# A change to a kernel

A Trainium2 kernel in raw Bass. Each change is traced through the code before it is run; then its result is given, and at the end why.

## The inputs

From the reference program:

~~~python
kernel_name = 'mk_adaln_d1_jaxref_r8_cd9d0f'
~~~

The reference program's inputs, by name, type and shape:

~~~text
L0_attn_x: float32 [1, 1024, 256]
L0_attn_W_to_kv: float32 [64, 256]
L0_attn_W_compress: float32 [32, 64]
L0_attn_ln_gamma: float32 [32]
L0_attn_ln_beta: float32 [32]
L0_attn_W_q_comp: float32 [32, 32]
L0_attn_W_kv_comp: float32 [64, 32]
L0_attn_W_comp2lat: float32 [64, 32]
L0_attn_W_out_res: float32 [256, 64]
L0_attn_b_out_res: float32 [256]
L0_ffn_gate_W_packed: int32 [2048, 128]
L0_ffn_gate_scales: float32 [2048, 8]
L0_ffn_up_W_packed: int32 [2048, 128]
L0_ffn_up_scales: float32 [2048, 8]
L0_ffn_down_W_packed: int32 [256, 1024]
L0_ffn_down_scales: float32 [256, 64]
L0_c: float32 [1, 256]
L0_wmod: float32 [256, 1536]
~~~

## The kernel

This version passes the check below. Parts that the changes do not touch are left out, as marked.

~~~python
from contextlib import ExitStack
import numpy as np
import concourse.bass as bass
from concourse import mybir
from concourse.alu_op_type import AluOpType as ALU
ACT = mybir.ActivationFunctionType
AX_X = mybir.AxisListType.X
F32 = mybir.dt.float32
F32R = mybir.dt.float32r
F16 = mybir.dt.float16
BF16 = mybir.dt.bfloat16
I32 = mybir.dt.int32
P = 128
T, D = 1024, 256
DLAT, DC = 64, 32
FF = 2048
TILES = T // P
HALF = 512
HT = HALF // P
KT = D // P
GROUPS = FF // (2 * P)
UNITS = 2 * GROUPS
WORDS = 3 * 2 * P
BLOCK = 32
REP = BLOCK // 2
EPS = 1e-5
SCALE = float(1.0 / np.sqrt(np.float32(DC)))
RSQRT_SEED = float(0x5F3759DF)
FP16_BIAS = 2.0 ** 14
C_ID, C_SELQ, C_SELK, C_MASK, C_MASKT, C_QM = 0, P, 2 * P, 3 * P, 4 * P, 5 * P
C_KM, C_OM, C_WM, C_N = C_QM + 1, C_QM + 2, C_QM + 3, C_QM + 4
A_KV, A_OUT, A_LAT, A_CMP, A_N = 0, D, 2 * D, 2 * D + 4 * DC, 2 * D + 5 * DC
QK = 3 * DC
OW = D + 2
B_QK, B_V, B_GAMMA, B_BETA, B_N = 0, 4 * DC, 5 * DC, 5 * DC + 1, 5 * DC + 2
SA, CA, GA, SB, CB, GB = range(6)
M_SA, M_CA, M_SB, M_CB, M_N = 0, 2, 4, 6, 8
RING = 3
N_LN1, N_LNC, N_LN2 = 0, 2, 4
DECODE_STEPS = 7
EARLY = 2
POOL_UNITS = 2 * (GROUPS - 1)
STEPS_AT_START = 11
H0_BLOCK = 4
H1_UNIT = 12
def build_block(nc, x, wmod, c_col, attn64, attn32, b_out, consts, rope, packed, scales, out):
    with ExitStack() as ctx:
        def sb(name, shape, dt=F32):
            return ctx.enter_context(nc.sbuf_tensor(name, shape, dt))
        def sem(name):
            return ctx.enter_context(nc.semaphore(name))
        ps = ctx.enter_context(nc.psum_tensor("ps", [P, 8, 512], F32))
        MODA_B, GA_B, WC_B, WO_B = 4, 5, 6, 7
        GATE, UP, Y = 0, 1, 2
# ... lines 55 to 68 left out
        mods = sb("mods", [P, M_N])
# ... lines 70 to 76 left out
        WOS = sb("WOS", [P, OW], F32R)
# ... lines 78 to 86 left out
        xn = sb("xn", [P, 2, HT, D])
        xnT = sb("xnT", [P, KT, HALF])
        hfull = xnT
# ... lines 90 to 94 left out
        QS = sb("QS", [P, 2, HALF], F32R)
        KS = sb("KS", [P, T], F32R)
        VS = sb("VS", [P, TILES, 2, P], F32R)
# ... lines 98 to 100 left out
        PF = sb("PF", [P, RING, HALF])
        PH = sb("PH", [P, RING, HALF], F32R)
        PL = sb("PL", [P, RING, HALF], F32R)
        o_hi = sb("o_hi", [P, HALF], F32R)
        OS = sb("OS", [P, HALF], F32R)
        H = sb("H", [P, 2, 2, 2, HALF], F32R)
        dec_a = sb("dec_a", [P, WORDS], I32)
        dec_b = sb("dec_b", [P, WORDS], I32)
        WS = sb("WS", [P, 2, 2, 2, 3, 2 * P], F32R)
# ... lines 110 to 113 left out
        IS = sb("IS", [P, 2, 2, HALF], F32R)
        ident = cst[:, C_ID:C_ID + P]
        x_in = [sem("x_in0"), sem("x_in1")]
        c_in, a64_in, a32_in, cst_in, bout_in, rope_in = sem("c_in"), sem("a64_in"), sem("a32_in"), sem("cst_in"), sem("bout_in"), sem("rope_in")
# ... lines 118 to 136 left out
        wcm_ready = sem("wcm_ready")
        wo_ready = sem("wo_ready")
        gab_ready = sem("gab_ready")
# ... lines 140 to 142 left out
        x1n_ready = sem("x1n_ready")
        x2n_ready = sem("x2n_ready")
        t1_done = sem("t1_done")
        t1_ready = sem("t1_ready")
        t2_done = sem("t2_done")
        c_done = sem("c_done")
# ... lines 149 to 160 left out
        s_done = sem("s_done")
        s_max = sem("s_max")
# ... lines 163 to 173 left out
        x1_ready = sem("x1_ready")
        h_full = sem("h_full")
        h_hi = sem("h_hi")
        h_lo = sem("h_lo")
# ... lines 178 to 186 left out
        def bank(b, n=512, p0=0, p1=P):
            return ps[p0:p1, b, 0:n]
        def wgroup(g):
            return wbuf[:, g].rearrange("p e (m n) -> p e m n", m=3)
        def pieces(h):
            return [(j, c0, min(c0 + 512, P * (HT * h + j + 1)))
                    for j in range(HT) for c0 in range(0, P * (HT * h + j + 1), 512)]
        def low_maker(k):
            pool = k >= HT and k % 2
            return p_lo[pool], len([j for j in range(k + 1) if (j >= HT and j % 2) == pool])
        def probs_low(engine, h, first, last):
            for b, k in blocks(h)[first:last]:
                c0 = first_col(h, b)
                engine.wait_ge(p_full, k + 1)
                engine.wait_ge(p_hi, k + 1)
                if k >= RING:
                    engine.wait_ge(pv_done, k - RING + 1)
                engine.tensor_tensor(PL[:, k % RING, c0:], PF[:, k % RING, c0:], PH[:, k % RING, c0:].bitcast(F32),
                                     ALU.subtract).then_inc(low_maker(k)[0], 1)
        def first_col(h, b):
            return max(0, P * (b - HT * h))
        def blocks(h):
            return [(b, b + HT * h) for b in range(HT * (h + 1))]
        def all_blocks(h):
            return sum(len(blocks(g)) for g in range(h + 1))
        def v_views(h):
            v_ps = bank(4 * h + 1, HT * DC).rearrange("p (j d) -> p j d", j=HT).unsqueeze(2).to_broadcast([P, HT, 3, DC])
            return v_ps, [VS[:, HT * h:HT * (h + 1), a, 0:QK].rearrange("p j (r d) -> p j r d", r=3) for a in range(2)]
        def inter_low(engine, n, b, later=True):
            engine.wait_ge(inter_done, n + 1)
            engine.wait_ge(i_hi, n + 1)
            if later:
                engine.wait_ge(down_done, n - 1)
            engine.tensor_tensor(IS[:, b, 1, :], inter[:, b, :], IS[:, b, 0, :].bitcast(F32),
                                 ALU.subtract).then_inc(i_lo, 1)
        def unit_banks(n):
            return (Y, Y + 1) if isinstance(n, int) and n == 1 else (GATE, UP)
        block = ctx.enter_context(nc.Block())
        @block.sync
        def _(sp):
            sp.dma_start(xres[:, 0:HT, :], x_d[:, 0:HT, :]).then_inc(x_in[0], 16)
            sp.dma_start(cst[:], consts).then_inc(cst_in, 16)
            sp.dma_start(wmod_sb[:, :, 0:2 * D], wmod_d[:, :, 0:2 * D]).then_inc(wmod_in[0], 16)
            sp.dma_start(xres[:, HT:, :], x_d[:, HT:, :]).then_inc(x_in[1], 16)
# ... lines 231 to 242 left out
        def _(act):
            act.dma_start(c_sb[:], c_col).then_inc(c_in, 16)
            act.dma_start(a64[:], attn64).then_inc(a64_in, 16)
            act.dma_start(a32[:], attn32).then_inc(a32_in, 16)
            act.dma_start(bout_sb[:], b_out.unsqueeze(0).to_broadcast([P, D])).then_inc(bout_in, 16)
            act.wait_ge(c_in, 16)
            act.activation(silu_t[:, 0, :], c_sb[:], ACT.Exp, scale=-1.0).then_inc(silu_exp, 1)
            def norm1_out(h):
                act.wait_ge(t1_done, h + 1)
                if h == 1:
                    act.wait_ge(c_done, 1)
                for k in range(KT):
                    act.activation(xnT[:, k, :], bank(4 * h + k), ACT.Copy).then_inc(t1_ready, 1)
            def qk_high(h):
                act.wait_ge(sel_done, h + 1)
                if h == 1:
                    act.wait_ge(qk_ready, 2)
                for j in range(2):
                    act.activation(qk_h[:, j, :], bank(4 * h + 2 + j), ACT.Copy).then_inc(qk_hi, 1)
            def v_high(h):
                act.wait_ge(qkv_done, h + 1)
                v_ps, (v_hi, _) = v_views(h)
                act.activation(v_hi, v_ps, ACT.Copy).then_inc(v_hi_ready, 1)
            def max_rows(h):
                act.wait_ge(m_done, h + 1)
                act.activation(QS[QK:P, h, :], bank(4 * h + 3, HALF, QK, P), ACT.Copy, scale=1.0 / DC).then_inc(m_ready, 1)
            def exps(h, first, last):
                for b, k in blocks(h)[first:last]:
                    c0 = first_col(h, b)
                    act.wait_ge(st_done, k + 1)
                    if k >= RING:
                        act.wait_ge(*low_maker(k - RING))
                        act.wait_ge(pv_done, k - RING + 1)
                    src = ps[:, 4 * h + b % 3, c0:HALF]
                    act.activation(PF[:, k % RING, c0:], src, ACT.Exp, scale=SCALE).then_inc(p_full, 1)
                    act.activation(PH[:, k % RING, c0:], src, ACT.Exp, scale=SCALE).then_inc(p_hi, 1)
            def out_high(h):
                act.wait_ge(pv_done, all_blocks(h))
                if h == 1:
                    act.wait_ge(o_ready, 1)
                act.activation(o_hi[:], bank(4 * h + 3), ACT.Copy).then_inc(o_hi_ready, 1)
            def stage_h(h, parts):
                act.wait_ge(t2_done, h + 1)
                act.wait_ge(modb_ready, 2)
                act.wait_ge(c_done, 2)
                if h == 1:
                    act.wait_ge(h_lo, 2)
                for e in parts:
                    act.activation(hfull[:, e, :], bank(4 * h + e), ACT.Identity, bias=mods[:, M_SB + e:M_SB + e + 1],
                                   scale=mods[:, M_CB + e:M_CB + e + 1]).then_inc(h_full, 1)
                for e in parts:
                    act.wait_ge(h_full, 2 * h + e + 1)
                    act.activation(H[:, h, 0, e, :], hfull[:, e, :], ACT.Copy).then_inc(h_hi, 1)
            def split_gu(G, g, static=True):
                if static and G < GROUPS:
                    act.wait_ge(dec_done, G + 1)
                if not static or G >= 2:
                    act.wait_ge(up_done, 2 * G - 2)
                par = G % 2 if static else g[1]
                src = wgroup(g if static else g[0])
                act.activation(WS[:, par, 0, :, 0:2, :], src[:, :, 0:2, :], ACT.Copy).then_inc(wgu_hi, 1)
            def split_d(G, g, static=True):
                if not static or G >= 2:
                    act.wait_ge(down_done, 2 * G - 2)
                par = G % 2 if static else g[1]
                src = wgroup(g if static else g[0])
                act.activation(WS[:, par, 0, :, 2, :], src[:, :, 2, :], ACT.Copy).then_inc(wd_hi, 1)
            def gelu(n, b, later=True):
                act.wait_ge(gate_done, n + 1)
                if later:
                    act.wait_ge(inter_done, n - 1)
                act.activation(gel[:, b, :], bank(unit_banks(n)[0]), ACT.Gelu_apprx_tanh).then_inc(gelu_done, 1)
            def inter_hi(n, b, later=True):
                act.wait_ge(inter_done, n + 1)
                if later:
                    act.wait_ge(down_done, n - 1)
                act.activation(IS[:, b, 0, :], inter[:, b, :], ACT.Copy).then_inc(i_hi, 1)
            norm1_out(0)
            v_high(0)
# ... lines 322 to 325 left out
            act.wait_ge(gb_done, 1)
            act.activation(gb_b[:], bank(WO_B, D), ACT.Copy).then_inc(gb_out, 1)
            out_high(0)
            v_high(1)
            split_gu(0, 0)
            split_d(0, 0)
            qk_high(1)
            max_rows(1)
            exps(1, 0, H0_BLOCK)
            stage_h(0, (0, 1))
            exps(1, H0_BLOCK, 2 * HT - 1)
            split_gu(1, 1)
            exps(1, 2 * HT - 1, 2 * HT)
            split_d(1, 1)
            for n in range(UNITS + 2):
                G = n // 2 + 1
                if n % 2 == 0 and G > 1:
                    split_gu(G, G % GROUPS)
                gelu(n, n % 2, n >= 2)
                if n == 0:
                    out_high(1)
                inter_hi(n, n % 2, n >= 2)
                if n % 2 and G > 1:
                    split_d(G, G % GROUPS)
                if n in (H1_UNIT, H1_UNIT + 1):
                    stage_h(1, (n - H1_UNIT,))
            with act.Fori(0, 3) as it:
                for j in range(4):
                    k = 2 + j // 2
                    if j % 2 == 0:
                        split_gu(2 * it + (GROUPS + k), (2 * it + k, k % 2), static=False)
                    n = 4 * it + (UNITS + 2 + j)
                    gelu(n, j % 2)
                    inter_hi(n, j % 2)
                    if j % 2:
                        split_d(2 * it + (GROUPS + k), (2 * it + k, k % 2), static=False)
            for n in range(2 * UNITS - 2, 2 * UNITS):
                gelu(n, n % 2)
                inter_hi(n, n % 2)
        @block.gpsimd
        def _(pool):
            pool.memset(idle[:], 0.0).then_inc(idle_ready, 1)
            for q, (dst, value) in enumerate(((power[:], -0.5), (KS[QK:P, :].bitcast(F32), 1.0),
# ... lines 369 to 371 left out
                if q:
                    pool.wait_ge(ones_ready, q)
                pool.memset(dst, value).then_inc(ones_ready, 1)
            pool.wait_ge(ones_ready, 6)
            def rsqrt(k):
                pool.wait_ge(var_ready[k], 1)
                pool.tensor_tensor(rstd[:, k, :], var[:, k, :], power[:], ALU.pow).then_inc(rstd_ready[k], 1)
            def add_bias(h):
                pool.wait_ge(gab_ready, 1)
                pool.wait_ge(x1n_ready, HT * (h + 1))
                for j in range(HT):
                    xt = xres[:, HT * h + j, :]
                    last = pool.tensor_tensor(xt, xt, gab[:], ALU.add)
                last.then_inc(xres_ready, 1)
            pool.wait_ge(a64_in, 16)
            pool.tensor_tensor(wsum[:], a64[:, A_KV:A_KV + D], a64[:, A_OUT:A_OUT + D], ALU.add).then_inc(wsum_ready, 1)
            rsqrt(N_LN1)
            pool.wait_ge(cst_in, 16)
            pool.tensor_copy(identb[:], ident).then_inc(bf_ready, 1)
            pool.tensor_copy(maskb[:].rearrange("p m n -> p (m n)"), cst[:, C_MASK:C_MASK + 2 * P]).then_inc(bf_ready, 1)
            rsqrt(N_LN1 + 1)
# ... lines 393 to 396 left out
            def low_gu(G, par, g):
                pool.wait_ge(wgu_hi, G + 1)
                pool.tensor_tensor(WS[:, par, 1, :, 0:2, :], wgroup(g)[:, :, 0:2, :],
                                   WS[:, par, 0, :, 0:2, :].bitcast(F32), ALU.subtract).then_inc(wgu_lo, 1)
            def low_d(G, par, g):
                pool.wait_ge(wd_hi, G + 1)
                pool.tensor_tensor(WS[:, par, 1, :, 2, :], wgroup(g)[:, :, 2, :],
                                   WS[:, par, 0, :, 2, :].bitcast(F32), ALU.subtract).then_inc(wd_lo, 1)
# ... lines 405 to 411 left out
            for n in range(POOL_UNITS):
                G = n // 2 + 1
# ... lines 414 to 425 left out
        def _(dve):
            steps = [0]
            def link(ins):
                steps[0] += 1
                ins.then_inc(chain, 1)
                dve.wait_ge(chain, steps[0])
            def layer_stats(h, k):
                tiles = range(HT * h, HT * (h + 1))
                for i in tiles:
                    dve.bn_stats(stats[:, i, :], xres[:, i, :]).then_inc(chain, 1)
                    steps[0] += 1
                dve.wait_ge(chain, steps[0])
                for i in tiles:
                    dve.bn_aggr(mv[:, i, :], stats[:, i, :]).then_inc(chain, 1)
                    steps[0] += 1
                dve.wait_ge(chain, steps[0])
                dve.tensor_scalar(var[:, k, :], mv[:, HT * h:HT * (h + 1), 1], EPS, None, ALU.add).then_inc(var_ready[k], 1)
            def stats1(h):
                dve.wait_ge(x_in[h], 16)
                layer_stats(h, N_LN1 + h)
            def norm1(h):
                dve.wait_ge(rstd_ready[N_LN1 + h], 1)
                for j in range(HT):
                    i = HT * h + j
                    dve.tensor_scalar(xn[:, h, j, :], xres[:, i, :], mv[:, i, 0:1], rstd[:, N_LN1 + h, j:j + 1],
                                      ALU.subtract, ALU.mult).then_inc(x1n_ready, 1)
            def stats2(h):
                dve.wait_ge(x1_ready, HT * (h + 1))
                layer_stats(h, N_LN2 + h)
            def norm2(h, tiles):
                dve.wait_ge(rstd_ready[N_LN2 + h], 1)
                for j in tiles:
                    i = HT * h + j
                    dve.tensor_scalar(xn[:, h, j, :].rearrange("p (e k) -> p e k", e=2),
                                      xres[:, i, :].rearrange("p (k e) -> p e k", e=2),
                                      mv[:, i, 0:1], rstd[:, N_LN2 + h, j:j + 1],
                                      ALU.subtract, ALU.mult).then_inc(x2n_ready, 1)
            def compress(h):
                dve.wait_ge(c_done, h + 1)
                link(dve.tensor_tensor(cc[:, h], bank(4 * h + 2, HT * DC).rearrange("p (j d) -> p j d", j=HT),
                                       cbias[:].unsqueeze(1).to_broadcast([P, HT, DC]), ALU.add))
                link(dve.tensor_tensor(csq[:, h], cc[:, h], cc[:, h], ALU.mult))
                link(dve.tensor_reduce(var[:, N_LNC + h, :], csq[:, h], AX_X, ALU.add))
                dve.tensor_scalar(var[:, N_LNC + h, :], var[:, N_LNC + h, :], 1.0 / DC, EPS,
                                  ALU.mult, ALU.add).then_inc(var_ready[N_LNC + h], 1)
            def normc(h):
                dve.wait_ge(rstd_ready[N_LNC + h], 1)
                dve.tensor_tensor(csq[:, h], cc[:, h], rstd[:, N_LNC + h, :].unsqueeze(2).to_broadcast([P, HT, DC]),
                                  ALU.mult).then_inc(chat_ready, 1)
            def gamma_beta(h):
                dve.wait_ge(cht_done, h + 1)
                dve.wait_ge(a32_in, 16)
                if h == 1:
                    dve.wait_ge(qkv_done, 1)
                dve.tensor_scalar(chT[:], bank(4 * h + 3, HALF, 0, DC), a32[:, B_GAMMA:B_GAMMA + 1],
                                  a32[:, B_BETA:B_BETA + 1], ALU.mult, ALU.add).then_inc(cht_ready, 1)
            def rotate(h):
                dve.wait_ge(qk_done, h + 1)
                dve.wait_ge(rope_in, 16)
                if h == 1:
                    dve.wait_ge(sel_done, 1)
                dve.tensor_tensor(prod[:], bank(4 * h), rope_sb[:, HALF * h:HALF * (h + 1)], ALU.mult).then_inc(prod_ready, 1)
            def split_v(h):
                v_ps, (v_hi, v_lo) = v_views(h)
                dve.wait_ge(v_hi_ready, h + 1)
                dve.tensor_tensor(v_lo, v_ps, v_hi.bitcast(F32), ALU.subtract).then_inc(v_ready, 1)
            def split_qk(h):
                dst = (QS[0:QK, h, :], KS[0:QK, HALF * h:HALF * (h + 1)])
                for j in range(2):
                    dve.wait_ge(qk_hi, 2 * h + j + 1)
                    dve.scalar_tensor_tensor(dst[j], qk_h[0:QK, j, :].bitcast(F32), cst[0:QK, C_QM + j:C_QM + j + 1],
                                             bank(4 * h + 2 + j, HALF, 0, QK), ALU.mult, ALU.add).then_inc(qk_ready, 1)
            def row_max(h, first, last):
                base = len(pieces(0)) * h
                for q in range(first, last):
                    j, c0, c1 = pieces(h)[q]
                    dst = nmax_p[:, j, c0 // 512:c0 // 512 + 1] if h else nmax[:, j:j + 1]
                    dve.wait_ge(s_done, base + q + 1)
                    dve.tensor_reduce(dst, bank(4 * h + q % 3, c1 - c0), AX_X, ALU.max, negate=True).then_inc(s_max, 1)
                if h and last == len(pieces(h)):
                    dve.wait_ge(s_max, base + last)
                    dve.tensor_reduce(nmax[:, HT:], nmax_p[:], AX_X, ALU.min).then_inc(nm_ready, 1)
            def out_stack(h):
                dve.wait_ge(o_hi_ready, h + 1)
                if h == 1:
                    dve.wait_ge(ao_done, HT)
                dve.scalar_tensor_tensor(OS[:], o_hi[:].bitcast(F32), cst[:, C_OM:C_OM + 1], bank(4 * h + 3),
                                         ALU.mult, ALU.add).then_inc(o_ready, 1)
            def residual1(h, tiles):
                dve.wait_ge(xres_ready, h + 1)
                for j in tiles:
                    i = HT * h + j
                    dve.wait_ge(ao_done, i + 1)
                    link(dve.reciprocal(rden[:, i:i + 1], ps[:, 4 * h + j, D:D + 1]))
                    dve.scalar_tensor_tensor(xres[:, i, :], ps[:, 4 * h + j, 0:D], rden[:, i:i + 1], xres[:, i, :],
                                             ALU.mult, ALU.add).then_inc(x1_ready, 1)
            def h_low(h, parts):
                for e in parts:
                    dve.wait_ge(h_hi, 2 * h + e + 1)
                    dve.tensor_tensor(H[:, h, 1, e, :], hfull[:, e, :], H[:, h, 0, e, :].bitcast(F32),
                                      ALU.subtract).then_inc(h_lo, 1)
            def decode(g, first=0, last=DECODE_STEPS):
                bits = wbuf[:, g, 0, :].bitcast(I32)
                vals = dec_a[:].bitcast(F16).rearrange("p (n e) -> p n e", e=2)
                if first == 0:
                    dve.wait_ge(grp_in[g], 32)
                    if g:
                        dve.wait_ge(dec_done, g)
                for s in range(first, last):
                    if s:
                        dve.wait_ge(chain, steps[0])
                    steps[0] += s < DECODE_STEPS - 1
                    if s == 0:
                        dve.tensor_scalar(dec_a[:], bits, 0xFF, None, ALU.bitwise_and).then_inc(chain, 1)
                    elif s == 1:
                        dve.tensor_scalar(dec_b[:], dec_a[:], 4097.0, None, ALU.mult).then_inc(chain, 1)
                    elif s == 2:
                        dve.tensor_scalar(dec_a[:], dec_b[:], 0x70007, 9, ALU.bitwise_and,
                                          ALU.logical_shift_left).then_inc(chain, 1)
                    elif s == 3:
                        dve.tensor_scalar(dec_b[:], dec_b[:], 0x80008, 12, ALU.bitwise_and,
                                          ALU.logical_shift_left).then_inc(chain, 1)
                    elif s == 4:
                        dve.tensor_tensor(dec_a[:], dec_a[:], dec_b[:], ALU.bitwise_or).then_inc(chain, 1)
                    elif s == 5:
                        dve.scalar_tensor_tensor(wbuf[:, g, 0, :], vals[:, :, 0], FP16_BIAS, wbuf[:, g, 1, :],
                                                 ALU.mult, ALU.mult).then_inc(chain, 1)
                    else:
                        dve.scalar_tensor_tensor(wbuf[:, g, 1, :], vals[:, :, 1], FP16_BIAS, wbuf[:, g, 1, :],
                                                 ALU.mult, ALU.mult).then_inc(dec_done, 1)
            def decode_more(first, last):
                for s in range(first, min(last, DECODE_STEPS * (GROUPS - EARLY))):
                    decode(EARLY + s // DECODE_STEPS, s % DECODE_STEPS, s % DECODE_STEPS + 1)
            def steps_before(n):
                return STEPS_AT_START + n if n <= 3 else STEPS_AT_START + 3 + 7 * (n - 3) // 2
            def inter_full(n, b, later=True):
                dve.wait_ge(up_done, n + 1)
                dve.wait_ge(gelu_done, n + 1)
                if later:
                    dve.wait_ge(i_hi, n - 1)
                    dve.wait_ge(i_lo, n - 1)
                dve.tensor_tensor(inter[:, b, :], bank(unit_banks(n)[1]), gel[:, b, :], ALU.mult).then_inc(inter_done, 1)
            def scale_out(h):
                for j in range(HT):
                    if j < 2:
                        dve.wait_ge(half_done, h + 1)
                    else:
                        dve.wait_ge(down_done, UNITS * (h + 1))
                    src = ps[:, Y + j // 2, D * (j % 2):D * (j % 2 + 1)]
                    dve.tensor_tensor(ys[:, j, :], src, gb_b[:], ALU.mult).then_inc(ys_ready, 1)
                    if h == 1 and j:
                        residual2(h, j - 1)
            def residual2(h, j):
                xt = xres[:, HT * h + j, :]
                dve.wait_ge(ys_ready, HT * h + j + 1)
                dve.tensor_tensor(xt, ys[:, j, :], xt, ALU.add).then_inc(y_ready, 1)
            stats1(0)
            dve.wait_ge(silu_exp, 1)
            link(dve.tensor_scalar(silu_t[:, 1, :], silu_t[:, 0, :], 1.0, None, ALU.add))
            link(dve.reciprocal(silu_t[:, 2, :], silu_t[:, 1, :]))
            dve.tensor_tensor(silu[:], c_sb[:], silu_t[:, 2, :], ALU.mult).then_inc(silu_ready, 1)
            norm1(0)
            dve.wait_ge(wc_done, 1)
            wc_ps = bank(WC_B, KT * DC).rearrange("p (k d) -> p k d", k=KT)
            link(dve.tensor_reduce(wc_mean[:], wc_ps, AX_X, ALU.add))
            link(dve.tensor_scalar(wc_mean[:], wc_mean[:], 1.0 / DC, None, ALU.mult))
            link(dve.tensor_tensor(wcc[:], wc_ps, wc_mean[:].unsqueeze(2).to_broadcast([P, KT, DC]), ALU.subtract))
            stats1(1)
            dve.wait_ge(moda_done, 1)
            dve.tensor_copy(mods[:, M_SA:M_SA + KT], bank(MODA_B)[:, M_SA:M_SA + KT]).then_inc(sa_ready, 1)
            link(dve.tensor_scalar(mods[:, M_CA:M_CA + KT], bank(MODA_B)[:, M_CA:M_CA + KT], 1.0, None, ALU.add))
            for k in range(KT):
                dve.tensor_scalar(wcm[:, k, :], wcc[:, k, :], mods[:, M_CA + k:M_CA + k + 1], None,
                                  ALU.mult).then_inc(wcm_ready, 1)
            def gate_floor(dst, src, tmp):
                link(dve.tensor_scalar(tmp[:, 0, :], src, 0.0, 2.0, ALU.is_ge, ALU.mult))
                link(dve.tensor_scalar(tmp[:, 0, :], tmp[:, 0, :], -1.0, None, ALU.add))
                link(dve.tensor_tensor(tmp[:, 1, :], src, tmp[:, 0, :], ALU.mult))
                link(dve.scalar_tensor_tensor(dst, tmp[:, 1, :], 0.25, tmp[:, 0, :], ALU.max, ALU.mult))
            dve.wait_ge(bias_done, 1)
            link(dve.tensor_copy(cbias[:], bank(WC_B)[:, 64:64 + DC]))
            norm1(1)
            compress(0)
            decode(0, 0, 2)
            normc(0)
            decode(0, 2, 4)
            gamma_beta(0)
            decode(0, 4, 5)
            rotate(0)
            dve.wait_ge(ga_done, 1)
            gate_floor(ga_b[:], bank(GA_B, D), ga_t)
            dve.wait_ge(bout_in, 16)
            dve.tensor_tensor(gab[:], ga_b[:], bout_sb[:], ALU.mult).then_inc(gab_ready, 1)
            split_v(0)
            split_qk(0)
            dve.wait_ge(wo_done, 1)
            link(dve.tensor_tensor(wo[:], bank(WO_B, D), ga_b[:], ALU.mult))
            link(dve.tensor_copy(wo_hi[:], wo[:]))
            dve.scalar_tensor_tensor(WOS[:, 0:D], wo_hi[:].bitcast(F32), cst[:, C_WM:C_WM + 1], wo[:],
                                     ALU.mult, ALU.add).then_inc(wo_ready, 1)
            row_max(0, 0, HT)
            dve.wait_ge(modb_done, 1)
            modb = bank(WC_B)[:, D:D + M_N]
            dve.tensor_copy(mods[:, M_SB:M_SB + KT], modb[:, M_SB:M_SB + KT]).then_inc(modb_ready, 1)
            dve.tensor_scalar(mods[:, M_CB:M_CB + KT], modb[:, M_CB:M_CB + KT], 1.0, None, ALU.add).then_inc(modb_ready, 1)
            decode(0, 5)
            compress(1)
# ... lines 633 to 643 left out
            residual1(0, range(HT - 1))
            split_qk(1)
            residual1(0, (HT - 1,))
            row_max(1, 0, len(pieces(1)))
            stats2(0)
            probs_low(dve, 1, 0, 1)
            norm2(0, range(HT))
            probs_low(dve, 1, 2, 3)
            decode(1, 6)
            decode_more(0, 3)
            h_low(0, (0, 1))
            decode_more(3, 5)
            probs_low(dve, 1, 4, 5)
            decode_more(5, 7)
            probs_low(dve, 1, 6, 7)
            decode_more(7, STEPS_AT_START)
            for n in range(UNITS + 2):
                inter_full(n, n % 2, n >= 2)
                if n == 0:
                    out_stack(1)
                elif n >= POOL_UNITS:
# ... lines 665 to 693 left out
        def _(pe):
            def mm(o, lhsT, rhs, start=True, stop=True):
                return pe.matmul(o, lhsT, rhs, start=start, stop=stop)
            def products(o, pairs):
                for k, (a, b) in enumerate(pairs):
                    last = mm(o, a, b, k == 0, k == len(pairs) - 1)
                return last
            def mod_columns(o, vec, paired):
                for k in range(KT):
                    base = vec * D + (k if paired else k * P)
                    step = 2 if paired else 1
                    for kt in range(KT):
                        last = mm(o[:, k:k + 1], wmod_sb[:, kt, base:base + step * (P - 1) + 1:step],
                                  silu[:, kt:kt + 1], kt == 0, kt == KT - 1)
                return last
            def stay_warm(b, count):
                for _ in range(count):
                    mm(bank(b), idle[:, 0:P], idle[:])
            pe.wait_ge(idle_ready, 1)
            stay_warm(WC_B, 14)
            pe.wait_ge(a64_in, 16)
            for k in range(KT):
                last = mm(bank(WC_B)[:, DC * k:DC * (k + 1)], a64[:, A_KV + P * k:A_KV + P * (k + 1)],
                          a64[:, A_CMP:A_CMP + DC])
            last.then_inc(wc_done, 1)
            pe.wait_ge(wsum_ready, 1)
            mm(bank(WO_B, D), a64[:, A_LAT:A_LAT + 4 * DC], wsum[:]).then_inc(wo_done, 1)
            stay_warm(MODA_B, 5)
            pe.wait_ge(silu_ready, 1)
            pe.wait_ge(wmod_in[0], 16)
            mod_columns(bank(MODA_B)[:, M_SA:M_SA + KT], SA, False)
            mod_columns(bank(MODA_B)[:, M_CA:M_CA + KT], CA, False).then_inc(moda_done, 1)
            def transpose1(h):
                pe.wait_ge(cst_in, 16)
                if h == 1:
                    pe.wait_ge(wcm_ready, KT)
                    pe.wait_ge(gab_ready, 1)
                for j in range(HT):
                    pe.wait_ge(x1n_ready, HT * h + j + 1)
                    for k in range(KT):
                        last = pe.transpose(ps[:, 4 * h + k, P * j:P * (j + 1)], xn[:, h, j, P * k:P * (k + 1)], ident)
                last.then_inc(t1_done, 1)
            def project_c(h):
                if h == 1:
                    pe.wait_ge(modb_ready, 2)
                pe.wait_ge(wcm_ready, KT)
                pe.wait_ge(t1_ready, KT * (h + 1))
                for j in range(HT):
                    last = products(ps[:, 4 * h + 2, DC * j:DC * (j + 1)],
                                    [(xnT[:, k, P * j:P * (j + 1)], wcm[:, k, :]) for k in range(KT)])
                last.then_inc(c_done, 1)
            def transpose_c(h):
                pe.wait_ge(chat_ready, h + 1)
                if h == 1:
                    pe.wait_ge(wo_ready, 1)
                for j in range(HT):
                    last = pe.transpose(ps[0:DC, 4 * h + 3, P * j:P * (j + 1)], csq[:, h, j, :], ident)
                last.then_inc(cht_done, 1)
            def project_qkv(h):
                pe.wait_ge(cht_ready, h + 1)
                pe.wait_ge(a32_in, 16)
                mm(bank(4 * h), a32[:, B_QK:B_QK + 4 * DC], chT[:]).then_inc(qk_done, 1)
                for j in range(HT):
                    last = mm(ps[:, 4 * h + 1, DC * j:DC * (j + 1)], chT[:, P * j:P * (j + 1)], a32[:, B_V:B_V + DC])
                last.then_inc(qkv_done, 1)
            def stack_qk(h):
                pe.wait_ge(prod_ready, h + 1)
                mm(bank(4 * h + 2), cst[:, C_SELQ:C_SELQ + P], prod[:])
                mm(bank(4 * h + 3), cst[:, C_SELK:C_SELK + P], prod[:]).then_inc(sel_done, 1)
            def scores(h, first, last):
                pe.wait_ge(qk_ready, 2 * (h + 1))
                pe.wait_ge(bf_ready, 2)
                pe.wait_ge(v_ready, h + 1)
                base = len(pieces(0)) * h
                for q in range(first, last):
                    j, c0, c1 = pieces(h)[q]
                    if q >= 3:
                        pe.wait_ge(s_max, base + q - 2)
                    i = HT * h + j
                    o = bank(4 * h + q % 3, c1 - c0)
                    diag = c1 == P * (i + 1)
                    last = mm(o, QS[0:QK, h, P * j:P * (j + 1)], KS[0:QK, c0:c1], True, not diag)
                    if diag:
                        last = mm(o[:, c1 - c0 - P:], identb[:], maskb[:, 0, :], False, True)
                    last.then_inc(s_done, 1)
            def max_rows(h):
                if h == 0:
                    pe.wait_ge(s_max, len(pieces(0)))
                else:
                    pe.wait_ge(nm_ready, 1)
                for j in range(HT):
                    i = HT * h + j
                    last = mm(ps[QK:P, 4 * h + 3, P * j:P * (j + 1)], nmax[:, i:i + 1].to_broadcast([P, DC]), ident)
                last.then_inc(m_done, 1)
            def key_scores(h, b, k):
                c0 = first_col(h, b)
                pe.wait_ge(m_ready, h + 1)
                pe.wait_ge(ones_ready, 6)
                if b >= 3:
                    pe.wait_ge(p_full, k - 2)
                    pe.wait_ge(p_hi, k - 2)
                diag = b >= HT * h
                last = mm(ps[:, 4 * h + b % 3, c0:HALF], KS[:, P * b:P * (b + 1)], QS[:, h, c0:], True, not diag)
                if diag:
                    last = mm(ps[:, 4 * h + b % 3, c0:c0 + P], identb[:], maskb[:, 1, :], False, True)
                last.then_inc(st_done, 1)
            def attend(h, b, k):
                c0 = first_col(h, b)
                pe.wait_ge(p_hi, k + 1)
                pe.wait_ge(*low_maker(k))
                end = len(blocks(h)) - 1
                for q, (v, p) in enumerate(((0, PH), (0, PL), (1, PH))):
                    last = mm(ps[:, 4 * h + 3, c0:HALF], VS[:, b, v, :], p[:, k % RING, c0:], b == 0 and q == 0, b == end and q == 2)
                last.then_inc(pv_done, 1)
            def output(h):
                pe.wait_ge(o_ready, h + 1)
                pe.wait_ge(wo_ready, 1)
                for j in range(HT):
                    mm(ps[:, 4 * h + j, 0:OW], OS[:, P * j:P * (j + 1)], WOS[:]).then_inc(ao_done, 1)
            def transpose2(h):
                for j in range(HT):
                    pe.wait_ge(x2n_ready, HT * h + j + 1)
                    for k in range(KT):
                        last = pe.transpose(ps[:, 4 * h + k, P * j:P * (j + 1)], xn[:, h, j, P * k:P * (k + 1)], ident)
                last.then_inc(t2_done, 1)
            def gate_up(n, G, h, par, e, first=False, later=True, after_own_banks=False):
                banks = unit_banks(n)
                if first:
                    pe.wait_ge(h_hi, 2 * (h + 1))
                    pe.wait_ge(h_lo, 2 * (h + 1))
                if e == 0:
                    pe.wait_ge(wgu_hi, G + 1)
                    pe.wait_ge(wgu_lo, G + 1)
                for m, (dst, done) in enumerate(zip(banks, (gate_done, up_done))):
                    if later:
                        pe.wait_ge((gelu_done, inter_done)[m], 1 if after_own_banks else n)
                    products(bank(dst), [(WS[:, par, a, k, m, P * e:P * (e + 1)], H[:, h, b, k, :])
                                         for a, b in ((0, 0), (0, 1), (1, 0)) for k in range(2)]).then_inc(done, 1)
            def down(n, G, h, par, e, first=False, last=False, any_h=None):
                pe.wait_ge(i_hi, n + 1)
                if e == 0:
                    pe.wait_ge(wd_hi, G + 1)
                    pe.wait_ge(wd_lo, G + 1)
                if first and h == 0:
                    pe.wait_ge(gelu_done, 2)
                    pe.wait_ge(inter_done, 2)
                elif first:
                    pe.wait_ge(ys_ready, HT)
                for m in range(2):
                    for q, (a, b) in enumerate(((0, 0), (1, 0), (0, 1))):
                        if b and m == 0:
                            pe.wait_ge(i_lo, n + 1)
                        for j in range(2):
                            ins = mm(ps[:, Y + m, D * j:D * (j + 1)], IS[:, e, b, P * (2 * m + j):P * (2 * m + j + 1)],
                                     WS[:, par, a, e, 2, :], first and q == j == 0, last and q == 2 and j == 1)
                    if last and m == 0:
                        ins.then_inc(half_done, 1)
                ins.then_inc(down_done, 1)
            transpose1(0)
            stay_warm(2, 4)
            pe.wait_ge(sa_ready, 1)
            products(bank(WC_B)[:, 64:64 + DC], [(mods[:, M_SA + k:M_SA + k + 1].to_broadcast([P, P]), wcc[:, k, :])
                                               for k in range(KT)]).then_inc(bias_done, 1)
            project_c(0)
            pe.wait_ge(wmod_in[1], 16)
            products(bank(GA_B, D), [(silu[:, k:k + 1].to_broadcast([P, P]), wmod_sb[:, k, GA * D:(GA + 1) * D])
                                   for k in range(KT)]).then_inc(ga_done, 1)
            stay_warm(3, 4)
            transpose_c(0)
            stay_warm(0, 3)
            project_qkv(0)
            stack_qk(0)
            transpose1(1)
            stay_warm(0, 2)
            scores(0, 0, HT)
            for m, vec in ((M_SB, SB), (M_CB, CB)):
# ... lines 870 to 882 left out
                                     for k in range(KT)]).then_inc(gb_done, 1)
            attend(0, 2, 2)
            attend(0, 3, 3)
            project_qkv(1)
            output(0)
            pe.wait_ge(gb_out, 1)
            stack_qk(1)
            stay_warm(4, 10)
            scores(1, 0, len(pieces(1)))
            stay_warm(7, 3)
            max_rows(1)
            stay_warm(4, 4)
            for b, k in blocks(1):
                key_scores(1, b, k)
                if b == 2 * HT - 2:
                    gate_up(0, 0, 0, 0, 0, first=True, later=False)
                if b >= 2:
                    attend(1, b - 2, k - 2)
                if b == H0_BLOCK - 1:
                    transpose2(0)
            gate_up(1, 0, 0, 0, 1, later=False)
            attend(1, b - 1, k - 1)
            attend(1, b, k)
            for n in range(1, UNITS + 3):
                if n > 1:
                    gate_up(n, n // 2, n // UNITS, n // 2 % 2, n % 2, first=n == UNITS, after_own_banks=n == 2)
                if n == 1:
                    output(1)
                elif n == H1_UNIT:
                    transpose2(1)
                d = n - 2
                if d >= 0:
                    down(d, d // 2, d // UNITS, d // 2 % 2, d % 2, first=d % UNITS == 0, last=d == UNITS - 1)
            with pe.Fori(0, 3) as it:
                for j in range(4):
                    u, d = 3 + j, 1 + j
                    gate_up(4 * it + (UNITS + u), 2 * it + (GROUPS + u // 2), 1, u // 2 % 2, u % 2)
                    down(4 * it + (UNITS + d), 2 * it + (GROUPS + d // 2), 1, d // 2 % 2, d % 2)
            n = 2 * UNITS - 1
            gate_up(n, n // 2, 1, n // 2 % 2, 1)
            for d in (n - 2, n - 1, n):
                down(d, d // 2, 1, d // 2 % 2, d % 2, last=d == n)
def kernel(**inputs):
    import concourse.bacc as bacc
# ... lines 927 to 955 left out
    def by_group(w):
        k = w.shape[1]
        return w.reshape(GROUPS, P, 2, k).transpose(0, 3, 2, 1).reshape(GROUPS, k, 2 * P)
    def down_by_group(w):
        return w.T.reshape(GROUPS, -1, D)
# ... lines 961 to 974 left out
    args = [nc.dram_tensor(k, v.shape, mybir.dt.from_np(v.dtype), kind="ExternalInput").ap() for k, v in ins.items()]
    out = nc.dram_tensor("out", (1, T, D), F32, kind="ExternalOutput").ap()
# ... lines 977 to 979 left out
~~~

## The check

Each version is built for the chip and then run in the instruction-level simulator with its race detector on. The run must end, and the outputs must be finite and agree with the reference within bounds. A version can fail by a data race, a semaphore race, a deadlock, NaN or inf, wrong values, a read of memory that it has not written, or a refusal by the build. The simulator fills memory that was never written with NaN and refuses most reads of bytes that still belong to an earlier tile.

## Change 1, to the kernel above

~~~diff
--- before.py
+++ after.py
@@ -251,7 +251,7 @@
                 act.wait_ge(t1_done, h + 1)
                 if h == 1:
                     act.wait_ge(c_done, 1)
-                for k in range(KT):
+                for k in range(KT) if h else (0,):
                     act.activation(xnT[:, k, :], bank(4 * h + k), ACT.Copy).then_inc(t1_ready, 1)
             def qk_high(h):
                 act.wait_ge(sel_done, h + 1)
@@ -281,18 +281,21 @@
                 if h == 1:
                     act.wait_ge(o_ready, 1)
                 act.activation(o_hi[:], bank(4 * h + 3), ACT.Copy).then_inc(o_hi_ready, 1)
-            def stage_h(h, parts):
-                act.wait_ge(t2_done, h + 1)
+            def stage_h0():
+                act.wait_ge(t2_done, 1)
                 act.wait_ge(modb_ready, 2)
-                act.wait_ge(c_done, 2)
-                if h == 1:
-                    act.wait_ge(h_lo, 2)
-                for e in parts:
-                    act.activation(hfull[:, e, :], bank(4 * h + e), ACT.Identity, bias=mods[:, M_SB + e:M_SB + e + 1],
-                                   scale=mods[:, M_CB + e:M_CB + e + 1]).then_inc(h_full, 1)
-                for e in parts:
-                    act.wait_ge(h_full, 2 * h + e + 1)
-                    act.activation(H[:, h, 0, e, :], hfull[:, e, :], ACT.Copy).then_inc(h_hi, 1)
+                for e in range(2):
+                    if e == 1:
+                        act.wait_ge(h_full, 1)
+                    act.activation(H[:, 0, 0, e, :], bank(e), ACT.Identity, bias=mods[:, M_SB + e:M_SB + e + 1],
+                                   scale=mods[:, M_CB + e:M_CB + e + 1]).then_inc(h_hi, 1)
+            def stage_h1(e):
+                act.wait_ge(t2_done, 2)
+                act.wait_ge(h_lo, 2)
+                act.activation(hfull[:, e, :], bank(4 + e), ACT.Identity, bias=mods[:, M_SB + e:M_SB + e + 1],
+                               scale=mods[:, M_CB + e:M_CB + e + 1]).then_inc(h_full, 1)
+                act.wait_ge(h_full, 2 + e + 1)
+                act.activation(H[:, 1, 0, e, :], hfull[:, e, :], ACT.Copy).then_inc(h_hi, 1)
             def split_gu(G, g, static=True):
                 if static and G < GROUPS:
                     act.wait_ge(dec_done, G + 1)
@@ -332,7 +335,7 @@
             qk_high(1)
             max_rows(1)
             exps(1, 0, H0_BLOCK)
-            stage_h(0, (0, 1))
+            stage_h0()
             exps(1, H0_BLOCK, 2 * HT - 1)
             split_gu(1, 1)
             exps(1, 2 * HT - 1, 2 * HT)
@@ -348,7 +351,7 @@
                 if n % 2 and G > 1:
                     split_d(G, G % GROUPS)
                 if n in (H1_UNIT, H1_UNIT + 1):
-                    stage_h(1, (n - H1_UNIT,))
+                    stage_h1(n - H1_UNIT)
             with act.Fori(0, 3) as it:
                 for j in range(4):
                     k = 2 + j // 2
@@ -501,7 +504,7 @@
                     j, c0, c1 = pieces(h)[q]
                     dst = nmax_p[:, j, c0 // 512:c0 // 512 + 1] if h else nmax[:, j:j + 1]
                     dve.wait_ge(s_done, base + q + 1)
-                    dve.tensor_reduce(dst, bank(4 * h + q % 3, c1 - c0), AX_X, ALU.max, negate=True).then_inc(s_max, 1)
+                    dve.tensor_reduce(dst, bank(4 * h + q % 4, c1 - c0), AX_X, ALU.max, negate=True).then_inc(s_max, 1)
                 if h and last == len(pieces(h)):
                     dve.wait_ge(s_max, base + last)
                     dve.tensor_reduce(nmax[:, HT:], nmax_p[:], AX_X, ALU.min).then_inc(nm_ready, 1)
@@ -519,6 +522,15 @@
                     link(dve.reciprocal(rden[:, i:i + 1], ps[:, 4 * h + j, D:D + 1]))
                     dve.scalar_tensor_tensor(xres[:, i, :], ps[:, 4 * h + j, 0:D], rden[:, i:i + 1], xres[:, i, :],
                                              ALU.mult, ALU.add).then_inc(x1_ready, 1)
+            def full_h0():
+                dve.wait_ge(t2_done, 1)
+                dve.wait_ge(c_done, 2)
+                for e in (1, 0):
+                    if e == 0:
+                        dve.wait_ge(h_hi, 1)
+                    dve.tensor_scalar(hfull[:, e, :], bank(e), mods[:, M_CB + e:M_CB + e + 1],
+                                      mods[:, M_SB + e:M_SB + e + 1], ALU.mult, ALU.add).then_inc(h_full, 1)
+                dve.wait_ge(h_full, 2)
             def h_low(h, parts):
                 for e in parts:
                     dve.wait_ge(h_hi, 2 * h + e + 1)
@@ -590,7 +602,8 @@
             link(dve.tensor_reduce(wc_mean[:], wc_ps, AX_X, ALU.add))
             link(dve.tensor_scalar(wc_mean[:], wc_mean[:], 1.0 / DC, None, ALU.mult))
             link(dve.tensor_tensor(wcc[:], wc_ps, wc_mean[:].unsqueeze(2).to_broadcast([P, KT, DC]), ALU.subtract))
-            stats1(1)
+            dve.wait_ge(t1_done, 1)
+            dve.tensor_copy(xnT[:, 1, :], bank(1)).then_inc(t1_ready, 1)
             dve.wait_ge(moda_done, 1)
             dve.tensor_copy(mods[:, M_SA:M_SA + KT], bank(MODA_B)[:, M_SA:M_SA + KT]).then_inc(sa_ready, 1)
             link(dve.tensor_scalar(mods[:, M_CA:M_CA + KT], bank(MODA_B)[:, M_CA:M_CA + KT], 1.0, None, ALU.add))
@@ -602,10 +615,11 @@
                 link(dve.tensor_scalar(tmp[:, 0, :], tmp[:, 0, :], -1.0, None, ALU.add))
                 link(dve.tensor_tensor(tmp[:, 1, :], src, tmp[:, 0, :], ALU.mult))
                 link(dve.scalar_tensor_tensor(dst, tmp[:, 1, :], 0.25, tmp[:, 0, :], ALU.max, ALU.mult))
+            stats1(1)
             dve.wait_ge(bias_done, 1)
             link(dve.tensor_copy(cbias[:], bank(WC_B)[:, 64:64 + DC]))
+            compress(0)
             norm1(1)
-            compress(0)
             decode(0, 0, 2)
             normc(0)
             decode(0, 2, 4)
@@ -650,9 +664,9 @@
             norm2(0, range(HT))
             probs_low(dve, 1, 2, 3)
             decode(1, 6)
-            decode_more(0, 3)
+            full_h0()
             h_low(0, (0, 1))
-            decode_more(3, 5)
+            decode_more(0, 5)
             probs_low(dve, 1, 4, 5)
             decode_more(5, 7)
             probs_low(dve, 1, 6, 7)
@@ -706,6 +720,16 @@
                         last = mm(o[:, k:k + 1], wmod_sb[:, kt, base:base + step * (P - 1) + 1:step],
                                   silu[:, kt:kt + 1], kt == 0, kt == KT - 1)
                 return last
+            def transpose1(h):
+                pe.wait_ge(cst_in, 16)
+                if h == 1:
+                    pe.wait_ge(wcm_ready, KT)
+                    pe.wait_ge(gab_ready, 1)
+                for j in range(HT):
+                    pe.wait_ge(x1n_ready, HT * h + j + 1)
+                    for k in range(KT):
+                        last = pe.transpose(ps[:, 4 * h + k, P * j:P * (j + 1)], xn[:, h, j, P * k:P * (k + 1)], ident)
+                last.then_inc(t1_done, 1)
             def stay_warm(b, count):
                 for _ in range(count):
                     mm(bank(b), idle[:, 0:P], idle[:])
@@ -718,21 +742,12 @@
             last.then_inc(wc_done, 1)
             pe.wait_ge(wsum_ready, 1)
             mm(bank(WO_B, D), a64[:, A_LAT:A_LAT + 4 * DC], wsum[:]).then_inc(wo_done, 1)
-            stay_warm(MODA_B, 5)
+            stay_warm(0, 3)
+            transpose1(0)
             pe.wait_ge(silu_ready, 1)
             pe.wait_ge(wmod_in[0], 16)
             mod_columns(bank(MODA_B)[:, M_SA:M_SA + KT], SA, False)
             mod_columns(bank(MODA_B)[:, M_CA:M_CA + KT], CA, False).then_inc(moda_done, 1)
-            def transpose1(h):
-                pe.wait_ge(cst_in, 16)
-                if h == 1:
-                    pe.wait_ge(wcm_ready, KT)
-                    pe.wait_ge(gab_ready, 1)
-                for j in range(HT):
-                    pe.wait_ge(x1n_ready, HT * h + j + 1)
-                    for k in range(KT):
-                        last = pe.transpose(ps[:, 4 * h + k, P * j:P * (j + 1)], xn[:, h, j, P * k:P * (k + 1)], ident)
-                last.then_inc(t1_done, 1)
             def project_c(h):
                 if h == 1:
                     pe.wait_ge(modb_ready, 2)
@@ -767,10 +782,10 @@
                 base = len(pieces(0)) * h
                 for q in range(first, last):
                     j, c0, c1 = pieces(h)[q]
-                    if q >= 3:
-                        pe.wait_ge(s_max, base + q - 2)
+                    if q >= 4:
+                        pe.wait_ge(s_max, base + q - 3)
                     i = HT * h + j
-                    o = bank(4 * h + q % 3, c1 - c0)
+                    o = bank(4 * h + q % 4, c1 - c0)
                     diag = c1 == P * (i + 1)
                     last = mm(o, QS[0:QK, h, P * j:P * (j + 1)], KS[0:QK, c0:c1], True, not diag)
                     if diag:
@@ -849,8 +864,6 @@
                     if last and m == 0:
                         ins.then_inc(half_done, 1)
                 ins.then_inc(down_done, 1)
-            transpose1(0)
-            stay_warm(2, 4)
             pe.wait_ge(sa_ready, 1)
             products(bank(WC_B)[:, 64:64 + DC], [(mods[:, M_SA + k:M_SA + k + 1].to_broadcast([P, P]), wcc[:, k, :])
                                                for k in range(KT)]).then_inc(bias_done, 1)
@@ -889,7 +902,8 @@
             stack_qk(1)
             stay_warm(4, 10)
             scores(1, 0, len(pieces(1)))
-            stay_warm(7, 3)
+            pe.wait_ge(x1_ready, HT)
+            stay_warm(3, 3)
             max_rows(1)
             stay_warm(4, 4)
             for b, k in blocks(1):
@@ -903,16 +917,14 @@
             gate_up(1, 0, 0, 0, 1, later=False)
             attend(1, b - 1, k - 1)
             attend(1, b, k)
-            for n in range(1, UNITS + 3):
-                if n > 1:
-                    gate_up(n, n // 2, n // UNITS, n // 2 % 2, n % 2, first=n == UNITS, after_own_banks=n == 2)
-                if n == 1:
+            for n in range(2, UNITS + 3):
+                gate_up(n, n // 2, n // UNITS, n // 2 % 2, n % 2, first=n == UNITS, after_own_banks=n == 2)
+                if n == 2:
                     output(1)
                 elif n == H1_UNIT:
                     transpose2(1)
                 d = n - 2
-                if d >= 0:
-                    down(d, d // 2, d // UNITS, d // 2 % 2, d % 2, first=d % UNITS == 0, last=d == UNITS - 1)
+                down(d, d // 2, d // UNITS, d // 2 % 2, d % 2, first=d % UNITS == 0, last=d == UNITS - 1)
             with pe.Fori(0, 3) as it:
                 for j in range(4):
                     u, d = 3 + j, 1 + j
~~~

### Trace

1. Hunks in order.
- ACT `norm1_out`: for h=0 only k=0 (bank 0 to `xnT[:,0]`, `t1_ready`).
- ACT `stage_h` becomes `stage_h0` (banks 0 and 1 straight to `H[:,0,0]`, `h_hi`) and `stage_h1(e)` (bank 4+e to `hfull`, then H); two call sites.
- DVE `row_max` and PE `scores`: `q % 3` becomes `q % 4`, the `s_max` wait shifts.
- DVE `full_h0`: banks 1 and 0 to `hfull`, `h_full`.
- DVE start: `stats1(1)` moves later, a copy of bank 1 to `xnT[:,1]` takes its place; `compress(0)` goes before `norm1(1)`.
- DVE: `full_h0()` before `h_low`; `decode_more(0, 3)` and `(3, 5)` merge.
- PE: `transpose1(0)` moves ahead of `mod_columns`; two warm-ups go and `stay_warm(0, 3)` arrives.
- PE: `stay_warm(7, 3)` becomes an `x1_ready` wait plus `stay_warm(3, 3)`.
- PE: the unit loop starts at 2, with `output(1)` after `gate_up(2)`.

2. `norm1_out`. `for k in range(KT) if h else (0,)` parses as a conditional iterable. For h=0 ACT adds 1 to `t1_ready` and the DVE copy adds 1. Could `project_c(0)` start with only one half? It waits `t1_ready` at `KT*(0+1)` = 2, the total of both, so neither order lets it through early. For h=1 ACT adds two more, after `c_done` 1, which itself follows `t1_ready` 2; the wait for 4 needs all. ACT reads bank 0 and DVE bank 1, so there is no same-bank access.

3. DVE start. Does the new `dve.wait_ge(t1_done, 1)` close a cycle? PE before it needs `idle_ready`, `a64_in`, `wsum_ready` (Pool, before any rsqrt), `cst_in`, and `x1n_ready` 1 to 4 from `norm1(0)`, which DVE issues earlier. `wc_done` comes from PE before `transpose1(0)`. PE then waits `silu_ready`, already issued by DVE. `moda_done` follows on PE, and DVE then waits for it. The chain is acyclic.

4. Pool in that stretch runs `rsqrt(N_LN1)`, two copies, `rsqrt(N_LN1 + 1)`, which needs `var_ready[1]` from the moved `stats1(1)`. DVE issues `stats1(1)` before `bias_done`, `compress(0)` and `norm1(1)`. PE reaches `bias_done` from `sa_ready`, given before `stats1(1)`. `compress(0)` needs `c_done` 1: `project_c(0)` needs `wcm_ready` 2 (before `stats1(1)`) and `t1_ready` 2. `norm1(1)` then waits for `rstd_ready[1]`, which Pool can give. The chain counter: every `link` waits before the next group; `layer_stats` adds 4, waits, adds 4, waits. `cbias` is linked before `compress(0)` reads it. The one unlinked product, `mods[:, M_SA..]`, is not read by DVE.

5. Removed warm-ups. `stay_warm(MODA_B, 5)` wrote all of bank 4; does any reader need it? DVE reads columns 0:2 and 2:4, each written by `mod_columns` with a start on `kt == 0`. `stay_warm(2, 4)` wrote bank 2; `project_c(0)` writes columns 0 to HT*DC with its own starts, and `compress` reads just those. The new `stay_warm(0, 3)` precedes `transpose1(0)` on PE, which overwrites all 512 columns. The later `stay_warm(0, 3)` follows `project_c(0)`, which waited for both copies of banks 0 and 1.

6. Scores, h=0. Pieces are 4, q=0..3 in banks 0..3; bank 3 is new. Is anything still reading bank 3? It held the stacked K projection, read by ACT `qk_high(0)` and DVE `split_qk(0)`; `scores` waits `qk_ready` 2, the second of which follows the bank 3 read and its `qk_hi`. `max_rows(0)` writes bank 3 only after `s_max` 4. Lines 870 to 882, holding code between `scores(0)` and that call, are left out and not guessed at.

7. Scores, h=1. Columns run to 640, 768, 896, 1024: two pieces each, 8 pieces, base 4. q=3 goes to bank 7, last read by `split_qk(1)`, covered by `qk_ready` 4. q=4 reuses bank 4 and waits `s_max` 4+4-3 = 5, the reduction of piece 0. q=7 waits 8, the reduction of piece 3, which used bank 7. The DVE side uses the same `q % 4`. `max_rows(1)` writes bank 7 after `nm_ready`, after all reductions.

8. Warm-up in bank 3. With piece 7 possibly being read from bank 7, a write there would collide; the line now targets bank 3. Who reads bank 3? `output(0)` wrote it and `residual1(0)` reads it, the reciprocal first. `x1_ready` reaches 4 only after tile 3's last read. Can this wait hang? DVE runs `residual1(0, (HT - 1,))` before `row_max(1, ...)`, and PE's wait for `s_max` 8 already needs that later code. `transpose2(0)` touches banks 0 and 1 only, and unit 1 writes 2 and 3 later on PE.

9. `stage_h0` with `full_h0`. ACT: bank 0, `h_hi` 1; wait `h_full` 1; bank 1, `h_hi` 2. DVE: bank 1, `h_full` 1; wait `h_hi` 1; bank 0, `h_full` 2; wait `h_full` 2. Do both ever sit on one bank? The Trainium skill's PSUM page says even read against read on one bank and quadrant collides. ACT's bank 1 follows DVE's bank 1, and DVE's bank 0 follows ACT's bank 0. Each first step waits only for `t2_done`, `modb_ready` and `c_done`, so the exchange cannot lock.

10. DVE reads `mods` that DVE wrote. The vector engine page says queue order alone does not make such a read safe. Is there a semaphore path? The writes raise `modb_ready` to 2, `project_c(1)` waits for it and raises `c_done` to 2, and `full_h0` waits `c_done` 2. The same wait orders the `hfull` writes after PE's reads of `xnT`. The operands are fp32 pointer scalars, multiply by CB then add SB, as ACT's scale and bias. Rounding differences between hi and full fall into `h_low`'s subtraction.

11. Could `t2_done` be held up by DVE blocking there? PE reaches `transpose2(0)` at b=3 after attending k=4 and 5. k=4's low part is DVE `probs_low(dve, 1, 0, 1)`, before; k=5 is Pool's. `exps` for k=7 waits `pv_done` 5, given by the k=4 attend. `norm2(0)` is done. Afterwards ACT goes on to b=4, and DVE supplies k=8 after `decode_more(0, 5)`. The merged decode keeps steps 0 to 4 contiguous.

12. `stage_h1` lost the `modb_ready` and `c_done` waits. ACT waited `modb_ready` 2 in `stage_h0`; `h_lo` 2 follows DVE's `c_done` 2 wait and its `hfull` reads. `h_full` stands at 2 by then, so waits 3 and 4 are met only by ACT's own increments. `gate_up(0)` rewrites banks 0 and 1 after `h_hi` 2 and `h_lo` 2, the latter after `h_full` 2.

13. `output(1)` after `gate_up(2)`. `gate_up(2)` needs `gelu_done` 1, `inter_done` 1, `wgu_hi` 2 and `wgu_lo` 2. DVE raises `inter_done` before `out_stack(1)`; ACT's `gelu(0)` precedes `out_high(1)`, which needs the finished attends and `o_ready` 1. `split_gu(1, 1)` runs before that loop. None of the printed lines there needs `ao_done` above 4. Pool's lines 405 to 411 and 414 to 425 are left out. Banks: units 0 and 2 use 0 and 1, `output(1)` 4 to 7, and `down(0)` still waits for gelu and inter 2. Dropping n=1 removes nothing else.

14. No fault was found on the printed lines. The riskiest new access is DVE and ACT both reading banks 0 and 1 in the h=0 staging, closed by `act.wait_ge(h_full, 1)` and `dve.wait_ge(h_hi, 1)`. What remains is a bank 3 use in the unseen lines around `max_rows(0)`. The forecast is a pass.

Verdict before the run: it passes the check (chance of passing: 86 in 100).

### Result

The version passed the check.

## Why change 1 passed

A near version failed with a data race:

~~~text
PsumBankConflict: PSUM bank conflict (core 0): DVE READ(ps) and the earlier PE WRITE(ps) both use PSUM bank 7, partitions 0-31, and nothing orders them: the earlier instruction is PE instruction #166 and engine DVE is only synchronized with PE instructions through #163.
Prior Instruction I-1477 :  PE Matmult out=[dt.float32@ps_set+3584:[[4096, 128], [1, 512]]] in=[dt.bfloat16@idle_set:[[512, 128], [1, 512]], dt.bfloat16@idle_set:[[512, 128], [1, 128]]] start_tensor_calc=True stop_tensor_calc=True tile_size=(128, 128) tile_position=(0, 0) 
[cut]
~~~

From that version to this one:

~~~diff
--- before.py
+++ after.py
@@ -903,5 +903,6 @@
             stay_warm(4, 10)
             scores(1, 0, len(pieces(1)))
-            stay_warm(7, 3)
+            pe.wait_ge(x1_ready, HT)
+            stay_warm(3, 3)
             max_rows(1)
             stay_warm(4, 4)
~~~

The place most easily broken is the warm-up after `scores(1, ...)`. With `q % 4`, the eight pieces of h=1 use banks 4 to 7, and the last, q=7, is in bank 7. PE issues the warm-up right after that piece, while DVE's `row_max` may still have to read it. Nothing before the warm-up waits for that reduction: the last `s_max` wait in `scores` is 4+7-3 = 8, which covers pieces 0 to 3 only.

The near version kept `stay_warm(7, 3)`. Its message names a PE matmul from `idle` into bank 7 (#166) and a DVE read there, with DVE synchronized only through #163. The three-matmul gap fits the three warm-ups after piece 7's product. The message does not name the piece; q=7 is likely, since piece 3 was reduced before q=7 was written.

`stay_warm(3, 3)` leaves bank 7 alone, and `pe.wait_ge(x1_ready, HT)` orders it after `residual1(0, (HT - 1,))` has read bank 3. `max_rows(1)` writes bank 7 only after `nm_ready`. In the original kernel `q % 3` kept the pieces in banks 4 to 6.

The deciding rule, that one bank and quadrant needs ordering between engines, is in the message and on the PSUM page.

On a chip. No chip run of this version is shown, and a pass in the simulator leaves that open.

The trace in hindsight. The forecast was right. Step 8 decided it: it saw that a write to bank 7 would collide with piece 7's reduction, and that `x1_ready` 4 frees bank 3. Step 7 supplied the bank counts.

Step 4 is false in "The one unlinked product, `mods[:, M_SA..]`": the `xnT[:, 1, :]` copy and the two `wcm` writes are also issued without `link`. DVE reads back neither of these values on the printed lines (`h_low` reads the same memory under the name `hfull`, but only after `full_h0` has rewritten it), so the step's conclusion stands.

Steps 6, 13 and 14 leave doubts at left-out lines, chiefly bank 3 near `max_rows(0)`. The pass settles those for the simulator only.

To carry over. When a rotation over PSUM banks is widened, check each filler matmul that writes the newly added bank against the last reader of the rotation, and check that the filler's replacement bank has a wait for its own last reader.
